# A change to a kernel

A Trainium2 kernel in raw Bass. Each change is traced through the code before it is run; then its result is given, and at the end why.

## The inputs

From the reference program:

~~~python
kernel_name = 'mk_decoder_preln_d1_seqx_r8_f1b4e3'
~~~

The reference program's inputs, by name, type and shape:

~~~text
x: float32 [32, 128, 128]
ctx_1024: float32 [32, 128, 128]
L0_attn_Wq: float32 [128, 128]
L0_attn_bq: float32 [128]
L0_attn_Wk: float32 [128, 128]
L0_attn_bk: float32 [128]
L0_attn_Wv: float32 [128, 128]
L0_attn_bv: float32 [128]
L0_attn_Wo: float32 [128, 128]
L0_attn_bo: float32 [128]
L0_xattn_Wq: float32 [128, 128]
L0_xattn_bq: float32 [128]
L0_xattn_Wk: float32 [128, 128]
L0_xattn_bk: float32 [128]
L0_xattn_Wv: float32 [128, 128]
L0_xattn_bv: float32 [128]
L0_ffn_centroids: float32 [8, 128]
L0_ffn_w1: float32 [8, 128, 512]
L0_ffn_b1: float32 [8, 512]
L0_ffn_w2: float32 [8, 512, 128]
L0_ffn_b2: float32 [8, 128]
L0_ffn_gamma: float32 [8, 128]
L0_ffn_beta: float32 [8, 128]
~~~

## The kernel

This version passes the check below. Parts that the changes do not touch are left out, as marked.

~~~python
import numpy as np
import concourse.bass as bass
from concourse import mybir
from contextlib import ExitStack
def preln_decoder_kernel(nc, T, out):
    F32 = mybir.dt.float32
    BF16 = mybir.dt.bfloat16
    I32 = mybir.dt.int32
    U32 = mybir.dt.uint32
    ALU = mybir.AluOpType
    ACT = mybir.ActivationFunctionType
    AX = mybir.AxisListType
    ds = bass.ds
    B, S, D = T["x"].shape
    E, _, F = T["w1"].shape
    H, HD = 16, 8
    G = 4
    NG = B // G
    GS = G * S
    TOPK = 32
    NPART = 3
    STK = NPART * NPART * HD
    HC = HD + 1
    FC = F // 128
# ... lines 25 to 34 left out
    q_scratch = nc.dram_tensor("q_parts", [H, NPART, HD, GS], BF16, kind="Internal").ap()
    k_scratch = nc.dram_tensor("k_parts", [H, NPART, HD, GS], BF16, kind="Internal").ap()
    rows = nc.dram_tensor("routed_rows", [B * S, PAY], F32, kind="Internal").ap()
    out_rows = out.rearrange("b s d -> (b s) d")
    with ExitStack() as stack:
        def sb(name, shape, dt=F32):
            return stack.enter_context(nc.sbuf_tensor(name, shape, dt))
        def ps(name, shape, dt=F32):
            return stack.enter_context(nc.psum_tensor(name, shape, dt))
        def sem(name):
# ... lines 45 to 51 stand in the diff
        cent_t = sb("cent_t", [128, E])
        gamma_t = sb("gamma_t", [128, E])
        beta_t = sb("beta_t", [128, E])
        bias_cols = sb("bias_cols", [128, 4])
        bv_col = sb("bv_col", [128, 1])
        bv_cols = sb("bv_cols", [128, 128])
        bo_rows = sb("bo_rows", [128, D])
# ... lines 59 to 64 left out
        ctx_in = sb("ctx_in", [128, GS])
# ... lines 66 to 82 left out
        xq = sb("xq", [128, GS])
# ... lines 84 to 89 left out
        xv = sb("xv", [128, 4 * G * H * HC])
        q_stack = sb("q_stack", [128, 2 * H * GS], BF16)
        k_stack = sb("k_stack", [128, 2 * H * GS], BF16)
        neg_hmax = sb("neg_hmax", [128, 2 * H])
        hmax_parts = sb("hmax_parts", [128, 2 * 128], BF16)
        hmax_t = sb("hmax_t", [128, 2 * 128], BF16)
        weights = sb("weights", [128, 4, GS])
        wsum_inv = sb("wsum_inv", [128, H])
        attended = sb("attended", [128, 2 * H * HD])
# ... lines 99 to 112 left out
        earlier = sb("earlier", [128, 128], BF16)
# ... lines 114 to 117 left out
        room = {"q": [q_stack[:, :].bitcast(F32), 0], "k": [k_stack[:, :].bitcast(F32), 0]}
        def carve(which, n, dt=F32):
# ... lines 120 to 122 left out
            assert at0 + words <= H * GS
# ... lines 124 to 134 left out
        lo_hot = carve("k", B * 128, BF16)
        hi_hot = carve("k", B * 2 * NTC, BF16)
        onehot = carve("k", E * B, BF16)
        s1_bank = ps("s1_bank", [128, 1024])
        s2_bank = ps("s2_bank", [128, 1024])
        pv_bank = ps("pv_bank", [128, 1024])
        self_bank = ps("self_bank", [128, 512])
# ... lines 142 to 148 stand in the diff
            xn_transposed xn_t_ready q_done q_ready k_done k_ready v_done v_ready scores_done scores_ready
            topk_step neg_max_ready self_exp probs_ready inv_ready probs_n_ready probs_transposed probs_t_ready
# ... lines 151 to 157 stand in the diff
            beta_made b1_done b1_ready w1_scaled iota_made
            route_step onehot_ready counts_done slots_ready tok_done tok_ready experts_ready
            row_transposed row_t_ready hid_done hid_ready w1_picked relu_ready
            y_done y_biased result_ready
            """.split()
        s = {n: sem(n) for n in names}
        row_gathered = [sem(f"row_gathered_{r}") for r in range(RING)]
# ... lines 165 to 170 left out
        def wait_alone(eng, semaphore, n):
            eng.wait_ge(semaphore, n)
            if not isinstance(n, int):
                eng.nop(nofuse=True)
        def at(t, start, n, p=128):
            return t[0:p, ds(start, n)]
# ... lines 177 to 180 left out
        def passes(eng, run):
            for g in range(-3, 2):
                run(g)
            with eng.Fori(2, NG - 4) as g:
                run(g)
            for g in range(NG - 4, NG + 1):
                run(g)
        def stages(g):
            if not isinstance(g, int):
                return True, True, True, True
# ... lines 191 to 196 stand in the diff
        eb = lambda ap: ap.rearrange("p (e b) -> p e b", b=B)
        chosen = carve("k", B * E)
        most = carve("k", B)
        counts = carve("k", 2 * E * B)
        running = carve("k", E * B)
        per_expert = carve("k", E)
        passed = carve("k", E * B)
# ... lines 204 to 214 left out
        after = carve("k", NTC * E)
# ... lines 216 to 220 left out
        def route_vector(dve):
# ... lines 222 to 226 left out
            dve.wait_ge(s["aff_ready"], NG)
            dve.wait_ge(s["iota_made"], 4)
            dve.wait_ge(s["attended_ready"], B)
            dve.wait_ge(s["s2_done"], 4 * B)
# ... lines 231 to 241 left out
            link(dve.tensor_copy(counts, s1_bank[:, 0:2 * E * B]))
# ... lines 243 to 294 left out
        def tiles(eng, step, first, last):
            for t in range(first, RING):
# ... lines 297 to 302 left out
        def tile(i, r, ahead):
            t = RING * i + r + ahead
            return t, (r + ahead) % RING, not isinstance(i, int) or 0 <= t < NTILE
# ... lines 306 to 308 left out
        def ffn_tensor(pe):
            pe.wait_ge(s["onehot_ready"], 1)
            pe.wait_ge(s["iota_made"], 4)
            pe.matmul(s1_bank[:, 0:E * B], earlier[:, :], onehot, start=True, stop=True)
            pe.matmul(s1_bank[:, E * B:2 * E * B], all_ones[:, :], onehot, start=True, stop=True)\
# ... lines 314 to 323 left out
            def step(i, r):
                t, k, there = tile(i, r, 1)
                if there:
# ... lines 327 to 330 left out
                    pe.transpose(cross_bank[:, 0:128], ffn_row[k][:, 0:D], ident[:, :]).then_inc(s["row_transposed"], 1)
                t, k, there = tile(i, r, 0)
                if there:
# ... lines 334 to 337 left out
                    for c in range(FC):
                        m = pe.matmul(s1_bank[:, (k % 2) * F + c * 128:(k % 2) * F + (c + 1) * 128],
# ... lines 340 to 342 left out
                if there:
# ... lines 344 to 348 left out
                    for c in range(FC):
                        m = pe.matmul(bank[:, 0:D], ffn_relu[k % 2][:, c * 128:(c + 1) * 128],
                                      at(w2, e * (FC * D) + c * D, D), start=c == 0, stop=c == FC - 1)
                    m.then_inc(s["y_done"], 1)
            tiles(pe, step, -1, NTILE + 1)
        def ffn_vector(dve):
            def step(i, r):
                t, k, there = tile(i, r, 1)
                if there:
# ... lines 358 to 362 left out
                    dve.tensor_tensor(by_chunk(ffn_hid[k % 2]), by_chunk(s1_bank[:, (k % 2) * F:(k % 2 + 1) * F]),
                                      spread(at(b1_cols, e * FC, FC).rearrange("p (c a) -> p c a", a=1), [128, FC, 128]),
                                      ALU.add).then_inc(s["hid_ready"], 1)
                t, k, there = tile(i, r, 0)
                if there:
# ... lines 368 to 370 left out
                    dve.tensor_tensor(ffn_y[k % 2], bank[:, 0:D], at(b2_rows, e * D, D), ALU.add).then_inc(s["y_biased"], 1)
# ... lines 372 to 378 left out
        def ffn_scalar(act):
            def step(i, r):
                t, k, there = tile(i, r, 1)
                if there:
# ... lines 383 to 385 left out
                    act.activation(ffn_row_t[k % 2], cross_bank[:, 0:128], ACT.Copy).then_inc(s["row_t_ready"], 1)
                t, k, there = tile(i, r, 2)
                if there:
# ... lines 389 to 391 left out
                    act.activation(ffn_w1[k % 2], at(w1, e * F, F), ACT.Copy).then_inc(s["w1_picked"], 1)
# ... lines 393 to 401 left out
        def ffn_pool(pool):
            wait_alone(pool, s["s2_done"], 4 * B)
            wait_alone(pool, s["tok_ready"], 2)
            wait_alone(pool, s["pay_stored"], 16 * NG)
# ... lines 406 to 422 left out
        def _(sp):
            def load_x(g):
                sp.dma_start(grouped(at(x_in, (g % 4) * GS, GS)),
                             T["x"][ds(g * G, G), :, :].rearrange("b s d -> s b d")).then_inc(s["x_loaded"], 16)
            def load_ctx(g):
                sp.dma_start(grouped(ctx_in[:, :]),
                             T["ctx_1024"][ds(g * G, G), :, :].rearrange("b s d -> s b d")).then_inc(s["ctx_loaded"], 16)
            load_x(0)
            column = lambda src: T[src].rearrange("(p a) -> p a", a=1)
            for dst, src in ((wq_t[:, :], T["wq_t"]), (wk_t[:, :], T["wk_t"]), (bias_cols[:, 0:1], column("bq")),
                             (bias_cols[:, 1:2], column("bk"))):
                sp.dma_start(dst, src).then_inc(s["qk_loaded"], 16)
            for dst, src in ((wv[:, :], T["wv"]), (wo_t[:, :], T["wo_t"]), (bv_col[:, :], column("bv")),
                             (bo_rows[:, :], T["bo"].partition_broadcast(128))):
                sp.dma_start(dst, src).then_inc(s["vo_loaded"], 16)
            wait_alone(sp, s["x_loaded"], 16)
            load_x(1)
            load_ctx(0)
            def store(g, name, parts, scratch, reads):
                for a in range(NPART):
                    if a == 0:
                        wait_alone(sp, s[name + "_split"], g + 1)
                        if later(g, 1):
                            wait_alone(sp, s[name + "_stacked"], 16 * reads * g)
                    sp.dma_start(scratch[:, a, :, :], parts[:, a, :]).then_inc(s[name + "_stored"], 16)
# ... lines 448 to 454 stand in the diff
                    src = scratch[:, a:a + n, :, :].rearrange("h c d t -> (c d) h t")
                    dst = stacked[row * HD:(row + n) * HD, ds(half(g) * H * GS, H * GS)]
                    sp.dma_start(dst.rearrange("p (h t) -> p h t", h=H), src).then_inc(s[name + "_stacked"], 16)
            def load_biases():
                wait_alone(sp, s["attn_done"], NG)
                wait_alone(sp, s["x_bo_ready"], NG)
                sp.dma_start(b1_cols[:, :], T["b1_t"]).then_inc(s["ffn_loaded"], 16)
                sp.dma_start(b2_rows, T["b2"].rearrange("e d -> (e d)").partition_broadcast(128)).then_inc(s["ffn_loaded"], 16)
            def run(g):
                has_f, has_c, has_e, has_s = stages(g)
                if isinstance(g, int) and g + 5 < NG:
                    if later(g, -1):
                        wait_alone(sp, s["x_bo_ready"], g + 2)
                    wait_alone(sp, s["x_loaded"], 16 * (g + 5))
                    load_x(g + 5)
                if not isinstance(g, int) or 0 <= g + 1 < NG:
                    stack_parts(g + 1, "xk", k_scratch, k_stack, K_PIECES)
                    stack_parts(g + 1, "xq", q_scratch, q_stack, Q_PIECES)
                if not isinstance(g, int) or 0 < g + 3 < NG:
                    wait_alone(sp, s["ctx_transposed"], g + 3)
                    wait_alone(sp, s["ctx_loaded"], 16 * (g + 3))
# ... lines 476 to 478 left out
                if isinstance(g, int) and g == NG - 3:
                    load_biases()
                if has_f:
                    wait_alone(sp, s["pay_ready"], g)
                    wait_alone(sp, s["alpha_ready"], g)
                    sp.dma_start(rows[ds((g - 1) * GS, GS), :].rearrange("(b s) c -> s b c", s=S),
                                 pay[:, :, :]).then_inc(s["pay_stored"], 16)
                if has_e:
                    store(g + 2, "xq", xq_parts, q_scratch, len(Q_PIECES))
            def load_ffn():
                for e in range(E):
                    sp.dma_start(at(w1, e * F, F), T["w1"][e, :, :]).then_inc(s["ffn_loaded"], 16)
                    sp.dma_start(at(w2, e * FC * D, FC * D).rearrange("p (c d) -> p c d", c=FC),
                                 T["w2"][e, :, :].rearrange("(c p) d -> p c d", c=FC)).then_inc(s["ffn_loaded"], 16)
            for g in range(-3, NG - 5):
# ... lines 494 to 496 left out
            with sp.Fori(NG - 5, NG - 3) as g:
                run(g)
            for g in range(NG - 3, NG):
                run(g)
            run(NG)
        def norm_stats(dve, n, src, base, g, ready, count):
# ... lines 503 to 505 left out
            for b in range(G):
                dve.bn_stats(stats[n][:, b, :], at(src, base + b * S, S)).then_inc(s[f"ln{n}_stats"], 1)
# ... lines 508 to 525 left out
        @block.gpsimd
        def _(pool):
            pool.memset(ident[:, :], 0.0).then_inc(s["consts_made"], 1)
            pool.memset(ident_bf[:, :], 0.0).then_inc(s["consts_made"], 1)
            pool.memset(minus_half[:, :], -0.5).then_inc(s["consts_made"], 1)
            wait_alone(pool, s["consts_made"], 3)
            for m in (ident, ident_bf):
# ... lines 533 to 557 stand in the diff
                    wait_alone(pool, s["xk_split"], g + 1)
                elif later(g, 1):
                    wait_alone(pool, s["xq_split"], g)
                pool.tensor_tensor(rest[:, :], full[:, :], parts[:, 0, :], ALU.subtract).then_inc(s[name + "_rest_ready"], 1)
            def split_last(g, name, rest, parts):
                wait_alone(pool, s[name + "_part1"], g + 1)
                pool.tensor_tensor(parts[:, 2, :], rest[:, :], parts[:, 1, :], ALU.subtract).then_inc(s[name + "_split"], 1)
            def add_attended(g, j):
                n = G * g + j
                wait_alone(pool, s["attended_ready"], n + 1)
                pool.tensor_tensor(at(x2, half(g) * GS + j * S, S), at(x1_bv, (g % 4) * GS + j * S, S),
                                   attended[:, (j % 2) * S:(j % 2 + 1) * S], ALU.add).then_inc(s["x2_ready"], 1)
            def first_norm(h):
# ... lines 571 to 575 left out
                norm_apply(pool, 0, h, at(x_in, (h % 4) * GS, GS), centred[:, :], xn[:, :], "xn_ready")
# ... lines 577 to 580 left out
            def run(g):
                has_f, has_c, has_e, has_s = stages(g)
                f, e, h = g - 1, g + 2, g + 3
                if isinstance(g, int) and g == NG - 1:
                    for expert in range(E // 2):
                        scale_w1(expert)
                if isinstance(g, int) and g == -2:
                    pool.memset(q_stack[:, :].bitcast(F32), 0.0).then_inc(s["xq_zeroed"], 1)
                    pool.wait_ge(s["vo_loaded"], N_VO)
                    pool.wait_ge(s["cross_loaded"], N_CROSS)
                if has_f:
                    add_attended(f, 3)
                if not isinstance(g, int) or 0 <= e - 1 < NG:
                    split_last(e - 1, "xq", rest, xq_parts)
                if has_e:
                    if later(e, 1):
                        wait_alone(pool, s["x1_ready"], e)
                    pool.tensor_tensor(grouped(x_bo[:, :]), grouped(at(x_in, (e % 4) * GS, GS)),
                                       spread(bo_rows[:, :].rearrange("p (a n) -> p a n", a=1), [128, G, S]),
                                       ALU.add).then_inc(s["x_bo_ready"], 1)
# ... lines 601 to 606 stand in the diff
                    add_attended(g, 0)
                if has_e:
                    split_last(e, "xk", rest, xk_parts)
                if has_f:
                    norm_rstd(pool, 2, f)
                    if later(f, 1):
                        wait_alone(pool, s["feats_transposed"], f)
                    norm_apply(pool, 2, f, at(x2, half(f) * GS, GS), centred[:, :], feats[:, :], "feats_ready")
# ... lines 615 to 621 left out
                if has_c:
                    add_attended(g, 1)
                if has_f:
# ... lines 625 to 634 left out
                    pool.tensor_tensor(pay[:, :, D:2 * D], grouped(at(x2, half(f) * GS, GS)), grouped(feats[:, :]),
                                       ALU.add).then_inc(s["base_ready"], 1)
                if has_c:
                    add_attended(g, 2)
                if isinstance(g, int) and g == NG - 1:
                    for expert in range(E // 2, E):
                        scale_w1(expert)
                if has_e:
                    pool.tensor_tensor(grouped(at(x1_bv, (e % 4) * GS, GS)), grouped(x1[:, :]),
# ... lines 644 to 650 left out
                if not isinstance(g, int) or h + 1 < NG:
# ... lines 652 to 654 left out
                if has_e:
                    split_rest(e, "xq", xq, rest, xq_parts)
# ... lines 657 to 661 left out
        def _(dve):
            def first_norm(h):
                norm_stats(dve, 0, x_in, (h % 4) * GS, h, "x_loaded", 16 * (h + 1))
                norm_moments(dve, 0, h)
            first_norm(0)
            def topk(g, r):
                for b in range(G):
# ... lines 669 to 673 left out
                    dve.max(best8[:, b, r, :], at(src, b * S, S)).then_inc(s["topk_step"], 1)
                for b in range(G):
                    src = scores if r == 0 else left
                    wait_alone(dve, s["topk_step"], 32 * g + 8 * r + b + 1)
                    dve.match_replace(at(left, b * S, S), best8[:, b, r, :], at(src, b * S, S), TAKEN)\
                       .then_inc(s["topk_step"], 1)
            def head_max(g, j, u):
                n, q = G * g + j, 16 * g + 4 * j + u
                dve.wait_ge(s["s1_done"], q + 1)
                bank = s1_bank[:, (u % 2) * GS:(u % 2 + 1) * GS]
                dve.tensor_reduce(neg_hmax[:, (j % 2) * H + u * 4:(j % 2) * H + u * 4 + 4], bank.rearrange("p (h k) -> p h k", k=S),
                                  AX.X, ALU.max, negate=True).then_inc(s["s1_max"], 1)
            def hmax_split(g, j):
                n, i = G * g + j, j % 2
                dve.wait_ge(s["s1_max"], 4 * n + 4)
                if later(n, 2):
                    dve.wait_ge(s["hmax_transposed"], n - 1)
                parts = [hmax_parts[:, i * 128 + a * H:i * 128 + (a + 1) * H] for a in range(2)]
                maxima = neg_hmax[:, i * H:(i + 1) * H]
                dve.tensor_copy(parts[0], maxima).then_inc(s["hmax_step"], 1)
                dve.wait_ge(s["hmax_step"], n + 1)
                dve.tensor_tensor(parts[1], maxima, parts[0], ALU.subtract).then_inc(s["hmax_split"], 1)
            def normalise(g, j):
                n, i = G * g + j, j % 2
                pv = pv_bank[:, i * 512:i * 512 + H * HC].rearrange("p (h c) -> p h c", c=HC)
                dve.wait_ge(s["pv_done"], 4 * n + 4)
                dve.reciprocal(wsum_inv[:, :], pv[:, :, HD]).then_inc(s["wsum_inv_ready"], 1)
                dve.wait_ge(s["wsum_inv_ready"], n + 1)
                if later(n, 2):
                    dve.wait_ge(s["x2_ready"], n - 1)
# ... lines 704 to 717 stand in the diff
                    place = b1_cols[:, expert * FC:(expert + 1) * FC]
                    if expert == 0:
                        dve.wait_ge(s["ffn_loaded"], N_FFN)
                    dve.wait_ge(s["b1_done"], expert + 1)
                    dve.tensor_tensor(place, self_bank[:, 0:F].rearrange("p (c n) -> p c n", c=FC)[:, :, 0], place, ALU.add).then_inc(s["b1_ready"], 1)
            def run(g):
                has_f, has_c, has_e, has_s = stages(g)
                f, e, h = g - 1, g + 2, g + 3
                if isinstance(g, int) and g == NG - 2:
                    dve.wait_ge(s["attn_done"], NG)
# ... lines 728 to 730 left out
                if not isinstance(g, int) or h + 1 < NG:
                    first_norm(h + 1)
                if isinstance(g, int) and g == -3:
                    dve.wait_ge(s["vo_loaded"], N_VO)
                    dve.tensor_copy(bv_cols[:, :], spread(bv_col[:, 0:1], [128, 128])).then_inc(s["bv_made"], 1)
                    dve.wait_ge(s["wvo_done"], 1)
                    dve.tensor_copy(wvo_t[:, :], cross_bank[:, 0:D]).then_inc(s["wvo_ready"], 1)
                    dve.tensor_copy(bvo_rows[:, :], cross_bank[:, D:2 * D]).then_inc(s["wvo_ready"], 1)
                if isinstance(g, int) and g == -1:
                    dve.wait_ge(s["ones_made"], 2)
                if has_f:
                    normalise(f, 3)
                if has_e:
                    wait_alone(dve, s["topk_step"], 32 * e + 29)
                    if later(e, 1):
                        dve.wait_ge(s["self_exp"], G * e)
# ... lines 747 to 755 stand in the diff
                        dve.wait_ge(s["probs_n_ready"], G * e)
                    for b in range(G):
                        dve.wait_ge(s["self_exp"], G * e + b + 1)
                        dve.scalar_tensor_tensor(at(probs, b * S, S), at(left, b * S, S), TAKEN, at(expd, b * S, S),
                                                 ALU.is_equal, ALU.mult, accum_out=prob_sum[:, b:b + 1])\
                           .then_inc(s["probs_ready"], 1)
                    dve.wait_ge(s["probs_ready"], G * e + G)
                    dve.reciprocal(prob_inv[:, :], prob_sum[:, :]).then_inc(s["inv_ready"], 1)
                    dve.wait_ge(s["inv_ready"], e + 1)
                    if later(e, 1):
                        dve.wait_ge(s["probs_transposed"], e)
                    for b in range(G):
                        dve.tensor_scalar(at(probs_n, b * S, S), at(probs, b * S, S), prob_inv[:, b:b + 1], 0.0,
                                          ALU.mult, ALU.max).then_inc(s["probs_n_ready"], 1)
# ... lines 770 to 783 stand in the diff
                    if later(e, 1):
                        dve.wait_ge(s["x1_bv_ready"], e)
                    dve.tensor_tensor(x1[:, :], cross_bank[:, :], x_bo[:, :], ALU.add).then_inc(s["x1_ready"], 1)
                    norm_stats(dve, 1, x1, 0, e, "x1_ready", e + 1)
                    norm_moments(dve, 1, e)
# ... lines 789 to 799 stand in the diff
                    if later(h, 2):
                        dve.wait_ge(s["attn_done"], h - 1)
                    dve.tensor_tensor(grouped(at(v, half(h) * GS, GS)), grouped(self_bank[:, :]),
                                      spread(bvo_rows[:, :].rearrange("p (a n) -> p a n", a=1), [128, G, S]),
                                      ALU.add).then_inc(s["v_ready"], 1)
                if has_f:
                    dve.wait_ge(s["aff_done"], g)
                    dve.tensor_copy(aff[:, ds(f * G, G), :],
                                    pv_bank[:, AFF:AFF + G * E].rearrange("p (b e) -> p b e", e=E))\
                       .then_inc(s["aff_ready"], 1)
# ... lines 810 to 816 stand in the diff
                        wait_alone(dve, s["aff_exp_ready"], f)
# ... lines 818 to 827 stand in the diff
                    dve.wait_ge(s["aff_exp_ready"], g)
                    dve.tensor_scalar(aff_den[:, :], aff_exp[:, :], 1.0, None, ALU.add).then_inc(s["aff_den_ready"], 1)
                expert_bias(g, 3)
                if has_f:
                    dve.wait_ge(s["aff_den_ready"], g)
                    if later(f, 1):
                        dve.wait_ge(s["pay_stored"], 16 * f)
# ... lines 835 to 838 left out
        def _(act):
            for dst, src in ((xwk_t, "xwk_t"), (xwv_t, "xwv_t"), (xwq_t, "xwq_t"), (cent_t, "cent_t"),
                             (gamma_t, "gamma_t"), (beta_t, "beta_t")):
                act.dma_start(dst[:, :], T[src]).then_inc(s["cross_loaded"], 16)
            for n, src in ((2, "xbq"), (3, "xbk")):
                act.dma_start(bias_cols[:, n:n + 1], T[src].rearrange("(p a) -> p a", a=1)).then_inc(s["cross_loaded"], 16)
            act.dma_start(xbv_rows[:, :], T["xbv"].partition_broadcast(128)).then_inc(s["cross_loaded"], 16)
            act.wait_ge(s["qk_loaded"], N_QK)
            def evacuate(dst, bank, done, count, ready, bias=None):
                act.wait_ge(s[done], count)
                if bias is None:
                    act.activation(dst, bank, ACT.Copy).then_inc(s[ready], 1)
                else:
                    act.activation(dst, bank, ACT.Identity, bias=bias_cols[:, bias:bias + 1]).then_inc(s[ready], 1)
            def exps(g, j, u):
                q = 16 * g + 4 * j + u
                act.wait_ge(s["s2_done"], q + 1)
                if later(g, 1) or q >= 4:
                    act.wait_ge(s["pv_done"], q - 3)
                act.activation(weights[:, u, :], s2_bank[:, (u % 2) * GS:(u % 2 + 1) * GS], ACT.Exp,
                               scale=HEAD_SCALE).then_inc(s["s2_exp"], 1)
# ... lines 860 to 867 stand in the diff
            def part1(g, name, rest, parts):
                act.wait_ge(s[name + "_rest_ready"], g + 1)
                act.activation(parts[:, 1, :], rest[:, :], ACT.Copy).then_inc(s[name + "_part1"], 1)
            def run(g):
                has_f, has_c, has_e, has_s = stages(g)
                e, h = g + 2, g + 3
                def step(n, before, after):
                    before()
                    if has_c:
# ... lines 877 to 885 stand in the diff
                        act.wait_ge(s["ones_made"], 2)
                    if has_e:
                        evacuate(ctx_t[:, :], cross_bank[:, :], "ctx_transposed", e + 1, "ctx_t_ready")
                def keys_and_weights():
                    if not isinstance(g, int) or 0 <= e - 1 < NG:
                        part1(e - 1, "xq", rest, xq_parts)
                    if has_e:
# ... lines 893 to 895 left out
                        evacuate(xk[:, :], cross_bank[:, :], "xk_done", e + 1, "xk_ready", 3)
# ... lines 897 to 900 left out
                        for b in range(G):
                            act.activation(at(expd, b * S, S), at(scores, b * S, S), ACT.Exp, bias=neg_max[:, b:b + 1],
                                           scale=SELF_SCALE).then_inc(s["self_exp"], 1)
                def values():
                    if has_e:
                        if later(e, 4):
                            act.wait_ge(s["pv_done"], 16 * (e - 3))
                        act.wait_ge(s["xv_done"], e + 1)
                        act.activation(at(xv, (e % 4) * G * H * HC, G * H * HC)
                                       .rearrange("p (n c) -> p n c", c=HC)[:, :, 0:HD],
                                       cross_bank[:, :].rearrange("p (n c) -> p n c", c=HD), ACT.Copy)\
                           .then_inc(s["xv_ready"], 1)
                def xn_out():
                    if has_s:
                        evacuate(xn_t[:, :], self_bank[:, :], "xn_transposed", h + 1, "xn_t_ready")
                def queries():
                    if has_s:
                        evacuate(q_t[:, :], self_bank[:, :], "q_done", h + 1, "q_ready", 0)
                def probs_out():
                    if has_e:
                        evacuate(probs_t[:, :], cross_bank[:, :], "probs_transposed", e + 1, "probs_t_ready")
                        part1(e, "xk", rest, xk_parts)
                def self_keys():
                    if has_s:
                        evacuate(k_t[:, :], self_bank[:, :], "k_done", h + 1, "k_ready", 1)
                def scores_out():
                    if has_s:
                        if later(h, 1):
                            act.wait_ge(s["topk_step"], 32 * h)
                        evacuate(scores[:, :], self_bank[:, :], "scores_done", h + 1, "scores_ready")
                def feats_out():
                    if has_f:
                        evacuate(feats_t[:, :], cross_bank[:, :], "feats_transposed", g, "feats_t_ready")
                def xn2_out():
                    if has_e:
                        evacuate(xn2_t[:, :], cross_bank[:, :], "xn2_transposed", e + 1, "xn2_t_ready")
                def cross_queries():
                    if has_e:
# ... lines 939 to 941 left out
                        evacuate(xq[:, :], cross_bank[:, :], "xq_done", e + 1, "xq_ready", 2)
                        part0(e, "xq", xq_parts, 2)
# ... lines 944 to 962 left out
        def _(pe):
            def transposed(src, bank, g, ready, count, done):
                pe.wait_ge(s[ready], count)
                for b in range(G):
                    m = pe.transpose(bank[:, b * S:(b + 1) * S], src(b), ident[:, :])
                m.then_inc(s[done], 1)
# ... lines 969 to 971 left out
            def stack_at(g, j, h):
                return half(g) * H * GS + h * GS + j * S
            def s1(g, j, u):
                q = 16 * g + 4 * j + u
                if later(g, 1) or q >= 2:
                    pe.wait_ge(s["s1_max"], q - 1)
                if j == 0 and u == 0:
                    pe.wait_ge(s["xq_stacked"], 16 * len(Q_PIECES) * (g + 1))
                    pe.wait_ge(s["xk_stacked"], 16 * len(K_PIECES) * (g + 1))
                if u == 1 and later(G * g + j, 1):
# ... lines 982 to 1002 stand in the diff
                pe.wait_ge(s["hmax_split"], n + 1)
                pe.transpose(hmax_bank, hmax_parts[:, (j % 2) * 128:(j % 2 + 1) * 128], ident_bf[:, :])\
                  .then_inc(s["hmax_transposed"], 1)
            def pv(g, j, u):
                n = G * g + j
                pe.wait_ge(s["s2_exp"], 4 * n + u + 1)
# ... lines 1009 to 1014 left out
                for i in range(4):
                    h = u * 4 + i
                    m = pe.matmul(pv_bank[:, (j % 2) * 512 + h * HC:(j % 2) * 512 + (h + 1) * HC],
                                  weights[:, u, i * S:(i + 1) * S],
                                  at(xv, (g % 4) * G * H * HC + (j * H + h) * HC, HC), start=True, stop=True)
                m.then_inc(s["pv_done"], 1)
            def run(g):
                has_f, has_c, has_e, has_s = stages(g)
                e, h, f = g + 2, g + 3, g - 1
# ... lines 1024 to 1045 stand in the diff
                    if isinstance(g, int) and g == -2:
                        pe.wait_ge(s["cross_loaded"], N_CROSS)
                        pe.wait_ge(s["wvo_ready"], 2)
                    if has_e:
# ... lines 1050 to 1056 stand in the diff
                        project(cross_bank, xwk_t, ctx_t, "ctx_t_ready", e + 1, "xk_done")
                def cross_values():
                    if has_e:
                        pe.wait_ge(s["xk_ready"], 2 * e + 2)
                        for b in range(G):
                            m = pe.matmul(cross_bank[:, b * D:(b + 1) * D], ctx_t[:, b * S:(b + 1) * S], xwv_t[:, :],
                                          start=True, stop=True)
# ... lines 1064 to 1072 left out
                def probs_rows():
                    if has_e:
                        pe.wait_ge(s["xv_ready"], e + 1)
                        transposed(lambda b: probs_n[:, b * S:(b + 1) * S], cross_bank, e, "probs_n_ready", G * e + G,
                                   "probs_transposed")
                def attention():
                    if has_e:
                        pe.wait_ge(s["probs_t_ready"], e + 1)
                        pe.wait_ge(s["v_ready"], e + 1)
                        for b in range(G):
                            m = pe.matmul(cross_bank[:, b * D:(b + 1) * D], probs_t[:, b * S:(b + 1) * S],
                                          at(v, half(e) * GS + b * D, D), start=True, stop=True)
# ... lines 1085 to 1096 left out
                def feats_rows():
                    if has_f:
                        if has_e:
                            pe.wait_ge(s["x1_ready"], e + 1)
                        if isinstance(g, int) and g == NG - 1:
                            pe.wait_ge(s["xq_ready"], 2 * NG)
                        transposed(lambda b: feats[:, b * S:(b + 1) * S], cross_bank, f, "feats_ready", f + 1,
# ... lines 1104 to 1113 left out
                def affinities():
                    if has_f:
                        pe.wait_ge(s["feats_t_ready"], f + 1)
                        if has_c:
# ... lines 1118 to 1122 left out
                def xn2_rows():
                    if has_e:
# ... lines 1125 to 1127 left out
                        transposed(lambda b: xn2[:, b * S:(b + 1) * S], cross_bank, e, "xn2_ready", e + 1,
                                   "xn2_transposed")
                def cross_queries():
                    if has_e:
                        project(cross_bank, xwq_t, xn2_t, "xn2_t_ready", e + 1, "xq_done")
                def expert_bias(n):
                    if isinstance(g, int) and NG - 2 <= g < NG:
                        expert = (g - (NG - 2)) * (E // 2) + n
                        if expert == 0:
                            pe.wait_ge(s["ffn_loaded"], N_FFN)
# ... lines 1138 to 1146 left out
                    pass
                step(0, context, cross_keys)
                step(1, cross_values, xn_rows)
                if isinstance(g, int) and g == -3:
                    pe.wait_ge(s["vo_loaded"], N_VO)
                    pe.matmul(cross_bank[:, 0:D], wv[:, :], wo_t[:, :], start=True, stop=True)
                    pe.wait_ge(s["bv_made"], 1)
# ... lines 1154 to 1160 stand in the diff
                step(3, attention, self_keys)
                expert_bias(1)
                step(4, self_scores, feats_rows)
                step(5, self_values, affinities)
                expert_bias(2)
                step(6, nothing, xn2_rows)
                step(7, nothing, cross_queries)
                expert_bias(3)
            pe.wait_ge(s["qk_loaded"], N_QK)
# ... lines 1170 to 1193 left out
~~~

## The check

Each version is built for the chip and then run in the instruction-level simulator with its race detector on. The run must end, and the outputs must be finite and agree with the reference within bounds. A version can fail by a data race, a semaphore race, a deadlock, NaN or inf, wrong values, a read of memory that it has not written, or a refusal by the build. The simulator fills memory that was never written with NaN and refuses most reads of bytes that still belong to an earlier tile.

## Change 1, to the kernel above

~~~diff
--- before.py
+++ after.py
@@ -45,7 +45,6 @@
             return stack.enter_context(nc.semaphore(name))
         ident = sb("ident", [128, 128])
         ident_bf = sb("ident_bf", [128, 128], BF16)
-        head_sel = sb("head_sel", [128, H, 128], BF16)
         minus_half = sb("minus_half", [128, G])
         wq_t, wk_t, wv, wo_t, wvo_t = (sb(n, [128, D]) for n in ("wq_t", "wk_t", "wv", "wo_t", "wvo_t"))
         xwq_t, xwk_t, xwv_t = (sb(n, [128, D]) for n in ("xwq_t", "xwk_t", "xwv_t"))
@@ -142,7 +141,7 @@
         cross_bank = ps("cross_bank", [128, 512])
         hmax_bank = s1_bank[:, 512:576].bitcast(BF16)
         AFF = 896
-        names = """x_loaded ctx_loaded qk_loaded vo_loaded cross_loaded ffn_loaded consts_made sel_made
+        names = """x_loaded ctx_loaded qk_loaded vo_loaded cross_loaded ffn_loaded consts_made
             ln0_stats ln0_moments ln0_var ln0_rstd ln0_centred xn_ready
             ln1_stats ln1_moments ln1_var ln1_rstd ln1_centred xn2_ready
             ln2_stats ln2_moments ln2_var ln2_rstd ln2_centred feats_ready
@@ -151,7 +150,7 @@
             attn_done x_bo_ready x1_ready x1_bv_ready
             xn2_transposed xn2_t_ready xq_done xq_ready xq_rest_ready xq_part1 xq_split xq_stored xq_stacked
             ctx_transposed ctx_t_ready xk_done xk_ready xk_rest_ready xk_part1 xk_split xk_stored xk_stacked xv_done xv_ready ones_made
-            s1_done s1_max hmax_step hmax_split hmax_transposed hmax_t_ready s2_done s2_exp pv_done
+            s1_done s1_max hmax_step hmax_split hmax_transposed hmax_t_ready hmax_stacked s2_done s2_exp pv_done
             wsum_inv_ready attended_ready x2_ready
             feats_transposed feats_t_ready aff_done aff_ready aff_max_ready aff_exp_ready aff_den_ready alpha_ready
             rstd2_step rstd2_ready base_ready pay_ready pay_stored bv_made xk_zeroed xq_zeroed wvo_done wvo_ready
@@ -191,6 +190,19 @@
             return 0 <= g - 1, 0 <= g < NG, 0 <= g + 2 < NG, g + 3 < NG
         def half(g):
             return g % 2
+        def batch_after(g, j, n):
+            g2, j2 = g + (j + n) // G, (j + n) % G
+            return None if isinstance(g2, int) and not 0 <= g2 < NG else (g2, j2)
+        def scores_of(g, n):
+            if isinstance(g, int) and not 0 <= g < NG:
+                first = {6: [(0, 0, w) for w in range(4)], 7: [(0, 1, 0), (0, 1, 1)]}
+                return first.get(n, []) if g == -1 else []
+            batch = batch_after(g, n // 2, 1 + n % 2)
+            return [(*batch, w) for w in ((2, 3), (0, 1))[n % 2]] if batch else []
+        def maxima_end(g, n):
+            if isinstance(g, int) and not 0 <= g < NG:
+                return (0, 0) if g == -1 and n == 6 else None
+            return batch_after(g, n // 2, 1) if n % 2 == 0 else None
         def later(g, first):
             return not isinstance(g, int) or g >= first
         be = lambda ap: ap.rearrange("p (b e) -> p b e", e=E)
@@ -448,7 +460,7 @@
             def stack_parts(g, name, scratch, stacked, pieces):
                 wait_alone(sp, s[name + "_stored"], 16 * NPART * (g + 1))
                 if not later(g, 1):
-                    sp.wait_ge(s[name + "_zeroed"], 1)
+                    sp.wait_ge(s[name + "_zeroed"], 1 if name == "xq" else 2)
                 if later(g, 2):
                     wait_alone(sp, s["s2_done"], 16 * (g - 1))
                 for row, a, n in pieces:
@@ -533,25 +545,18 @@
                 pool.affine_select(out=m[:, :], in_=m[:, :], compare_op=ALU.not_equal, fill=1.0, base=0,
                                    pattern=[[-1, 128]], channel_multiplier=1).then_inc(s["consts_made"], 1)
             def later_constants():
-                pool.memset(head_sel[:, :, :], 0.0).then_inc(s["consts_made"], 1)
                 pool.memset(xv[:, :], 1.0).then_inc(s["ones_made"], 1)
                 pool.memset(hmax_parts[:, :], 0.0).then_inc(s["ones_made"], 1)
                 pool.memset(earlier[:, :], 1.0).then_inc(s["consts_made"], 1)
                 pool.memset(all_ones[:, :], 1.0).then_inc(s["consts_made"], 1)
                 pool.iota(iota_i[:, :], pattern=[[1, 128]], base=0, channel_multiplier=0).then_inc(s["consts_made"], 1)
                 pool.iota(place_i[:, :], pattern=[[0, 1]], base=1, channel_multiplier=1).then_inc(s["consts_made"], 1)
-                wait_alone(pool, s["consts_made"], 10)
+                wait_alone(pool, s["consts_made"], 9)
                 pool.affine_select(out=earlier[:, :], in_=earlier[:, :], compare_op=ALU.is_gt, fill=0.0, base=0,
                                    pattern=[[1, 128]], channel_multiplier=-1).then_inc(s["iota_made"], 1)
                 pool.tensor_copy(iota_f[:, :], iota_i[:, :]).then_inc(s["iota_made"], 1)
                 pool.tensor_copy(place_f[:, :], place_i[:, :]).then_inc(s["iota_made"], 1)
                 pool.memset(pay[:, :, 2 * D:PAY], 0.0).then_inc(s["iota_made"], 1)
-                for i in range(2):
-                    if i > 0:
-                        wait_alone(pool, s["sel_made"], i)
-                    pool.affine_select(out=head_sel[:, :, :], in_=head_sel[:, :, :], compare_op=ALU.not_equal, fill=1.0,
-                                       base=-H * i, pattern=[[-1, H], [0, 128]], channel_multiplier=1)\
-                        .then_inc(s["sel_made"], 1)
             def split_rest(g, name, full, rest, parts):
                 wait_alone(pool, s[name + "_ready"], 2 * g + 2)
                 if name == "xq":
@@ -601,6 +606,9 @@
                     split_rest(e, "xk", xk, rest, xk_parts)
                 if isinstance(g, int) and g == -2:
                     pool.memset(k_stack[:, :].bitcast(F32), 0.0).then_inc(s["xk_zeroed"], 1)
+                    wait_alone(pool, s["xk_zeroed"], 1)
+                    pool.memset(k_stack[64:96, :], 1.0).then_inc(s["xk_zeroed"], 1)
+                    wait_alone(pool, s["xk_zeroed"], 2)
                 if has_c:
                     if later(g, 2):
                         wait_alone(pool, s["pay_ready"], g - 1)
@@ -704,14 +712,11 @@
                 dve.tensor_tensor(attended[:, i * S:(i + 1) * S].rearrange("p (h d) -> p h d", d=HD), pv[:, :, 0:HD],
                                   spread(wsum_inv[:, :].rearrange("p (h a) -> p h a", a=1), [128, H, HD]),
                                   ALU.mult).then_inc(s["attended_ready"], 1)
-            def next_maxima(g, j, u):
-                g2, j2 = (g, j + 1) if j + 1 < G else (g + 1, 0)
-                if isinstance(g2, int) and not 0 <= g2 < NG:
-                    return
-                head_max(g2, j2, u)
-                head_max(g2, j2, u + 1)
-                if u == 2:
-                    hmax_split(g2, j2)
+            def next_maxima(g, n):
+                for g2, j2, w in scores_of(g, n):
+                    head_max(g2, j2, w)
+                    if w == 3:
+                        hmax_split(g2, j2)
             def expert_bias(g, n):
                 if isinstance(g, int) and NG - 2 <= g < NG:
                     expert = (g - (NG - 2)) * (E // 2) + n
@@ -747,9 +752,9 @@
                     dve.tensor_scalar(neg_max[:, :], best8[:, :, 0, 0], -SELF_SCALE, None, ALU.mult)\
                        .then_inc(s["neg_max_ready"], 1)
                 if has_c:
-                    next_maxima(g, 0, 0)
+                    next_maxima(g, 0)
                 if has_c:
-                    next_maxima(g, 0, 2)
+                    next_maxima(g, 1)
                 if has_e:
                     wait_alone(dve, s["topk_step"], 32 * e + 32)
                     if later(e, 1):
@@ -770,14 +775,14 @@
                 expert_bias(g, 0)
                 if has_c:
                     normalise(g, 0)
-                    next_maxima(g, 1, 0)
+                    next_maxima(g, 2)
                 if has_f:
                     norm_stats(dve, 2, x2, half(f) * GS, f, "x2_ready", G * g)
                     if later(f, 1):
                         dve.wait_ge(s["rstd2_ready"], f)
                     norm_moments(dve, 2, f)
                 if has_c:
-                    next_maxima(g, 1, 2)
+                    next_maxima(g, 3)
                 if has_e:
                     dve.wait_ge(s["attn_done"], e + 1)
                     dve.wait_ge(s["x_bo_ready"], e + 1)
@@ -789,11 +794,11 @@
                 expert_bias(g, 1)
                 if has_c:
                     normalise(g, 1)
-                    next_maxima(g, 2, 0)
+                    next_maxima(g, 4)
                 if has_s:
                     topk(h, 0)
                 if has_c:
-                    next_maxima(g, 2, 2)
+                    next_maxima(g, 5)
                 if has_s:
                     topk(h, 1)
                     dve.wait_ge(s["v_done"], h + 1)
@@ -810,7 +815,7 @@
                 expert_bias(g, 2)
                 if has_c:
                     normalise(g, 2)
-                    next_maxima(g, 3, 0)
+                next_maxima(g, 6)
                 if has_f:
                     wait_alone(dve, s["aff_ready"], g)
                     if later(f, 1):
@@ -818,10 +823,7 @@
                     dve.tensor_reduce(aff_max[:, :], aff[:, ds(f * G, G), :], AX.X, ALU.max).then_inc(s["aff_max_ready"], 1)
                 if has_s:
                     topk(h, 2)
-                if has_c or isinstance(g, int) and g == -1:
-                    if not has_c:
-                        next_maxima(g, 3, 0)
-                    next_maxima(g, 3, 2)
+                next_maxima(g, 7)
                 if has_s:
                     topk(h, 3)
                 if has_f:
@@ -860,8 +862,14 @@
             def hmax_out(g, j):
                 n, i = G * g + j, j % 2
                 if later(n, 2):
-                    act.wait_ge(s["s2_done"], 4 * (n - 1))
-                evacuate(hmax_t[:, i * 128:(i + 1) * 128], hmax_bank, "hmax_transposed", n + 1, "hmax_t_ready")
+                    act.wait_ge(s["hmax_stacked"], 32 * (n - 1))
+                rows_of = hmax_t[:, i * 128:(i + 1) * 128]
+                evacuate(rows_of, hmax_bank, "hmax_transposed", n + 1, "hmax_t_ready")
+                act.wait_ge(s["hmax_t_ready"], n + 1)
+                for a in range(2):
+                    place = at(q_stack, half(g) * H * GS, H * GS)[STK + a:STK + a + 1, :]
+                    act.dma_start(place.rearrange("p (h t) -> p h t", h=H)[:, :, j * S:(j + 1) * S],
+                                  rows_of[a * H:(a + 1) * H, :]).then_inc(s["hmax_stacked"], 16)
             def part0(g, name, parts, bias):
                 act.activation(parts[:, 0, :], cross_bank[:, :], ACT.Identity, bias=bias_cols[:, bias:bias + 1])\
                    .then_inc(s[name + "_ready"], 1)
@@ -877,9 +885,8 @@
                         exps(g, n // 2, n % 2 * 2)
                         exps(g, n // 2, n % 2 * 2 + 1)
                     after()
-                    g2, j2 = (g, n // 2 + 1) if n // 2 + 1 < G else (g + 1, 0)
-                    if n % 2 == 1 and (has_c or n == 7) and not (isinstance(g2, int) and not 0 <= g2 < NG):
-                        hmax_out(g2, j2)
+                    if maxima_end(g, n):
+                        hmax_out(*maxima_end(g, n))
                 def context():
                     if isinstance(g, int) and g == -2:
                         act.wait_ge(s["cross_loaded"], N_CROSS)
@@ -982,21 +989,19 @@
                     pe.wait_ge(s["hmax_t_ready"], G * g + j)
                 for i in range(4):
                     o = stack_at(g, j, 4 * u + i)
-                    m = pe.matmul(s1_bank[:, (u % 2) * GS + i * S:(u % 2) * GS + (i + 1) * S], at(q_stack, o, S),
-                                  at(k_stack, o, S), start=True, stop=True)
+                    m = pe.matmul(s1_bank[:, (u % 2) * GS + i * S:(u % 2) * GS + (i + 1) * S], at(q_stack, o, S, STK),
+                                  at(k_stack, o, S, STK), start=True, stop=True)
                 m.then_inc(s["s1_done"], 1)
             def s2(g, j, u):
                 q = 16 * g + 4 * j + u
                 if later(g, 1) or q >= 2:
                     pe.wait_ge(s["s2_exp"], q - 1)
                 if u == 0:
-                    pe.wait_ge(s["hmax_t_ready"], G * g + j + 1)
+                    pe.wait_ge(s["hmax_stacked"], 32 * (G * g + j + 1))
                 for i in range(4):
                     o = stack_at(g, j, 4 * u + i)
-                    to = s2_bank[:, (u % 2) * GS + i * S:(u % 2) * GS + (i + 1) * S]
-                    pe.matmul(to, at(k_stack, o, S), at(q_stack, o, S), start=True, stop=False)
-                    m = pe.matmul(to, head_sel[:, u * 4 + i, :], hmax_t[:, (j % 2) * 128:(j % 2 + 1) * 128],
-                                  start=False, stop=True)
+                    m = pe.matmul(s2_bank[:, (u % 2) * GS + i * S:(u % 2) * GS + (i + 1) * S], at(k_stack, o, S),
+                                  at(q_stack, o, S), start=True, stop=True)
                 m.then_inc(s["s2_done"], 1)
             def hmax_rows(g, j):
                 n = G * g + j
@@ -1024,22 +1029,16 @@
                 def step(n, before, after):
                     before()
                     j, u = n // 2, n % 2 * 2
-                    g2, j2 = (g, j + 1) if j + 1 < G else (g + 1, 0)
-                    ahead = not isinstance(g2, int) or 0 <= g2 < NG
-                    if has_c and u == 0:
+                    if has_c:
                         s2(g, j, u)
                         s2(g, j, u + 1)
-                    if ahead and (has_c or n == 7):
-                        for w in (u, u + 1) if has_c else range(4):
-                            s1(g2, j2, w)
-                    if has_c and u == 2:
-                        s2(g, j, u)
-                        s2(g, j, u + 1)
+                    for g2, j2, w in scores_of(g, n):
+                        s1(g2, j2, w)
                     after()
                     if has_c:
                         pv(g, j, u)
-                    if ahead and u == 2 and (has_c or n == 7):
-                        hmax_rows(g2, j2)
+                    if maxima_end(g, n):
+                        hmax_rows(*maxima_end(g, n))
                     if has_c:
                         pv(g, j, u + 1)
                 def context():
@@ -1050,7 +1049,7 @@
                         pe.wait_ge(s["ctx_loaded"], 16 * (e + 1))
                         if later(e, 1):
                             pe.wait_ge(s["xq_ready"], 2 * e)
-                        transposed(lambda b: ctx_in[:, b * S:(b + 1) * S], cross_bank, e, "consts_made", 10,
+                        transposed(lambda b: ctx_in[:, b * S:(b + 1) * S], cross_bank, e, "consts_made", 9,
                                    "ctx_transposed")
                 def cross_keys():
                     if has_e:
@@ -1154,7 +1153,6 @@
                     pe.matmul(cross_bank[:, D:2 * D], bv_cols[:, :], wo_t[:, :], start=True, stop=True)\
                       .then_inc(s["wvo_done"], 1)
                 if isinstance(g, int) and g == -2:
-                    pe.wait_ge(s["sel_made"], 2)
                     pe.wait_ge(s["ones_made"], 2)
                 expert_bias(0)
                 step(2, queries, probs_rows)
~~~

### Trace

1. Hunks in order.
 - `head_sel` and `sel_made` go; `hmax_stacked` is added.
 - New helpers `batch_after`, `scores_of`, `maxima_end` pick the batches for each step.
 - SP: `stack_parts` waits `xk_zeroed` for 2, and `xq_zeroed` for 1.
 - Pool: `consts_made` target 10 becomes 9; the selector code goes; `k_stack[64:96, :]` is set to 1.0.
 - DVE: `next_maxima(g, n)` covers n = 0..7, with `s1_max` and `hmax_split`.
 - ACT: `hmax_out` copies `hmax_bank` to `hmax_t`, then issues two DMAs into `q_stack` rows 72 and 73.
 - PE: `s1` contracts over STK = 72 rows; `s2` is one matmul over 128 rows, waiting on `hmax_stacked`; the step order changes; the `sel_made` wait goes.

2. Constants. Pool makes 3 memsets and 2 affine selects (5), then `earlier`, `all_ones`, `iota_i`, `place_i`: 9. Both 9s agree. `sel_made` has no remaining use in the printed lines. `hmax_parts` and `xv` remain under `ones_made` 2, which PE and DVE still wait for.

3. Is the new contraction the same arithmetic? STK = 3·3·8 = 72, so data rows are 0..71. After the memsets `k_stack` is 1 in rows 64..95 and 0 in rows 96..127; the stack DMAs overwrite 64..71. `q_stack` is 0 from row 72, and rows 72 and 73 then receive the maxima. In `s2`, rows 72 and 73 give 1·hi + 1·lo per query column, rows 74..95 give 1·0, and rows 96..127 give 0·0. The removed matmul selected partition h and 16+h of `hmax_t`, the same two numbers. `s1` uses `at(q_stack, o, S, STK)`, so stale maxima and the ones stay out of it. The values match.

4. Layout of the DMA. `hmax_parts` column a·16+h becomes partition a·16+h of `hmax_t`, with 128 query tokens along the free axis. The destination is row 72+a, column half·8192 + h·512 + j·128 + t. `stack_at` gives half·H·GS + h·GS + j·S: equal. The destination has shape [1,16,128], the source [16,128]; element count 2048 and order agree, and the destination's later dims stay inside one partition, which the Trainium skill (DMA: Bandwidth & Descriptors) requires. Whether the builder objects to the extra leading 1 is not shown. Both sides are BF16, so no cast is asked of an ACT-issued DMA.

5. Can the ones be overtaken? The zero memset raises `xk_zeroed` to 1, Pool waits, the ones memset raises it to 2, and SP waits for 2 before the first `k_stack` DMA. Closed by `sp.wait_ge(s[name + "_zeroed"], 1 if name == "xq" else 2)`. Could ACT's rows 72 and 73 precede the `q_stack` zeroing? The chain is `xq_zeroed`, SP, `xq_stacked`, PE `s1`, `s1_done`, DVE split, `hmax_transposed`, ACT. It is ordered.

6. The schedule by hand.
 - g = -1, n = 6: `(0,0,0..3)`, then the end of batch 0. n = 7: `(0,1,0)`, `(0,1,1)`.
 - g = 0, n = 0: `(0,1,2..3)`, end of batch 1. n = 1: `(0,2,0..1)`. n = 2: `(0,2,2..3)`, end of batch 2.
 - Middle g, n = 5: `(g+1,0,0..1)`; n = 6: `(g+1,0,2..3)`, end of `(g+1,0)`; n = 7: `(g+1,1,0..1)`.
 - g = NG-1, n = 4: `(g,3,2..3)`; n = 5, 6, 7 give None. At g = NG and g ≤ -2 the lists are empty.
 Every q occurs once and in rising order, so `s1_done` q+1 and `s1_max` q-1 keep their meaning. PE, DVE and ACT use the same helpers.

7. PSUM bank conflict on the second bank of `s1_bank`? `hmax_bank` is columns 512..575, in the bank of odd u. `hmax_rows(n)` waits `hmax_split`, which follows `s1_max` 4n+4, so DVE has finished reading. The next writer is `s1` of batch n+1 with u = 1; it waits `hmax_t_ready` ≥ n+1, so ACT has evacuated. At g = -1, n = 7, `(0,1,1)` waits for 1, supplied by ACT at its step 6. No overlap.

8. Are two DMAs sharing `hmax_stacked` a semaphore race? The Trainium skill (DMA: Bandwidth & Descriptors) warns that partial increments of a later DMA can satisfy a wait meant for an earlier one. `s2` of batch n waits 32(n+1), the total of all batches through n. Is batch n+1 already in flight then? ACT issues it after `exps(g, j, 0)` of batch n, which waits `s2_done` 4n+1; that `s2` passed its wait for 32(n+1). So batch n has fully landed before batch n+1 starts. ACT's wait 32(n-1) in `hmax_out(n)` is already met by complete increments. The two DMAs of one batch are only awaited as a pair. This closes.

9. Reuse of bytes. `hmax_t` slot i is rewritten at n+2, after 32(n+1) and the chain in step 8. The DMA reads it only after `act.wait_ge(s["hmax_t_ready"], n + 1)`. `q_stack` rows 72 and 73 of a half and column j were last read by `s2` two groups earlier; ACT has waited their `s2_done` in `exps`. SP's writes use rows 0..71, disjoint from these. SP reuse for group g+1 waits `s2_done` 16g, covering group g-1, the last reader of the half.

10. Deadlock from scoring earlier? PE now needs `xq_stacked` and `xk_stacked` for g+1 at step 5. SP does `stack_parts(g+1)` near the start of run(g); its `xq` stores come from the end of run(g-1), needing `xq_split` g+2. Pool makes that at the start of run(g) from ACT's `part1(e - 1, "xq", ...)` in `keys_and_weights`, which evacuates the keys that PE's `cross_values` needs at step 1. At g = -1 step 6 the same chain serves group 0. The unseen `xk` store lines are presumed unchanged.

11. Cross-engine order within a group. DVE n = 1 needs PE step 1, whose `(g,2,1)` needs ACT's step 0 evacuation, which needs DVE n = 0. DVE `normalise(g,0)` needs pv at PE step 1, before n = 2. DVE n = 3 needs PE step 3, whose `attention` needs probabilities that DVE made before. DVE n = 5 follows `topk(h,0)`, whose scores come from PE step 4. `normalise(g,2)` needs pv of PE step 5 and precedes n = 6 at PE step 6. `s2` before `s1` in odd steps: u = 3 waits for 4n+2 exps, given in ACT's previous step. In even steps PE transposes before `pv(g, j, u + 1)`, and ACT does both exps before `hmax_out`. No cycle appears.

12. Operands. The Pool memset starts at partition 64 with 32 partitions in SBUF; matmuls of K = 72 and K = 128 start at partition 0; the DMAs touch only SBUF. Inside the loop ACT's DMA follows a register-valued `act.wait_ge` without the `wait_alone` form that SP uses; the Trainium skill does not say whether that matters, and no printed line refuses it.

13. Routing reuses both stacks only after `s2_done` 4·B, and each batch's maxima DMA lands before its `s2`. SBUF use shrinks by 4 KiB per partition.

14. Weighing. No fault is found. The riskiest access is ACT's DMA into `q_stack` rows 72 and 73, closed by `pe.wait_ge(s["hmax_stacked"], 32 * (G * g + j + 1))` with the `s2_done` wait in `exps`. What remains is a builder objection to the DMA's shape or to its wait. The forecast is a pass.

Verdict before the run: it passes the check (chance of passing: 77 in 100).

### Result

The version passed the check.

## Why change 1 passed

A near version failed with a data race:

~~~text
RaceCondition: Serialization hazard (Pool instruction with Q7 core 0 writing SBUF partitions 64-79 then Pool instruction with Q7 core 4 writing SBUF partitions 64-79): the earlier instruction is Pool instruction #31 and engine Pool is only synchronized with Pool instructions through #30 when the current instruction issues; two Q7 cores both reading, or both writing, the same 16 SBUF partitions at the same time can corrupt data and hang the Pool engine (seen on trn2 hardware). Make the Pool engine wait for the earlier instruction's completion before it issues the current one.
Earlier instruction:
[cut]
~~~

From that version to this one:

~~~diff
--- before.py
+++ after.py
@@ -196,11 +196,11 @@
         def scores_of(g, n):
             if isinstance(g, int) and not 0 <= g < NG:
-                ahead = [(0, 0, w) for w in range(4)] + [(0, 1, 0), (0, 1, 1)]
-                return ahead if g == -1 and n == 7 else []
+                first = {6: [(0, 0, w) for w in range(4)], 7: [(0, 1, 0), (0, 1, 1)]}
+                return first.get(n, []) if g == -1 else []
             batch = batch_after(g, n // 2, 1 + n % 2)
             return [(*batch, w) for w in ((2, 3), (0, 1))[n % 2]] if batch else []
         def maxima_end(g, n):
             if isinstance(g, int) and not 0 <= g < NG:
-                return (0, 0) if g == -1 and n == 7 else None
+                return (0, 0) if g == -1 and n == 6 else None
             return batch_after(g, n // 2, 1) if n % 2 == 0 else None
         def later(g, first):
@@ -609,4 +609,5 @@
                     wait_alone(pool, s["xk_zeroed"], 1)
                     pool.memset(k_stack[64:96, :], 1.0).then_inc(s["xk_zeroed"], 1)
+                    wait_alone(pool, s["xk_zeroed"], 2)
                 if has_c:
                     if later(g, 2):
@@ -815,5 +816,5 @@
                 if has_c:
                     normalise(g, 2)
-                    next_maxima(g, 6)
+                next_maxima(g, 6)
                 if has_f:
                     wait_alone(dve, s["aff_ready"], g)
~~~

The place most easily broken is Pool's new `pool.memset(k_stack[64:96, :], 1.0)`. Its operand starts at partition 64, so Q7 core 0 writes partitions 64-79. In an instruction starting at partition 0, those partitions belong to core 4. The rule, from the message, is that two cores must not both write, or both read, the same 16 partitions at once, so Pool must wait for completion between them.

Two waits keep this right. `wait_alone(pool, s["xk_zeroed"], 1)` separates the full-height zero memset from the ones memset. `wait_alone(pool, s["xk_zeroed"], 2)` separates the ones memset from whatever Pool issues next.

Of these two waits the near version lacked only the second. It also scored the first batches all at `n == 7` of g = -1 and kept `next_maxima(g, 6)` under `has_c`; neither difference touches a Pool instruction. Its message names exactly core 0 writing 64-79, then core 4 writing 64-79, with Pool synchronized only through #30 when #31 is the earlier instruction. Instruction #31 is then the ones memset. The later one is likely `split_last(e, "xk", rest, xk_parts)`, since `has_c` is false at g = -2. Its wait on `xk_part1` comes from ACT and does not cover #31. The bytes differ (`k_stack` against `xk_parts`), so no data dependence would have suggested a wait. SP's wait for 2 protects SP's DMAs, not Pool's next instruction.

On a chip. No chip run of this version is shown, and a pass in the simulator leaves that open.

The trace in hindsight. The pass was reached without testing the risk that the near version exposes. Step 5 decided the memsets, but only for zeroing before ones and ones before SP's DMA; it is true as far as it goes. Step 12 noted that the memset "starts at partition 64" and stopped at legality, with no core map and no look at the next Pool instruction. Step 1 left out the trailing `wait_alone(pool, s["xk_zeroed"], 2)`. Recounted and right: 9 constants, 72 rows, the step lists, 32(n+1), 4 KiB. Step 10 rested on left-out `xk` store lines ("presumed unchanged"). The result settles step 4's doubt about the leading 1 and, for the checker only, step 12's about ACT's wait.

To carry over. When a change adds a Pool instruction whose operand starts at a partition other than 0, map its Q7 cores from that start and check for a completion wait against the Pool instructions both before and after it, even where the buffers differ.
